# Pacing of the indirect row scatters that the GpSimd queue issues in both layers

A Trainium2 kernel in raw Bass, reviewed for correctness before it was run.

## The reference

~~~python
import numpy as np
import jax
import jax.numpy as jnp
def _softmax(x, axis=-1):
    return jax.nn.softmax(x, axis=axis)
def _gelu(x):
    return jax.nn.gelu(x, approximate=True)
def _silu(x):
    return jax.nn.silu(x)
def _sigmoid(x):
    return jax.nn.sigmoid(x)
def _layernorm(x, axis=-1, eps=1e-05):
    m = jnp.mean(x, axis=axis, keepdims=True)
    v = jnp.var(x, axis=axis, keepdims=True)
    return (x - m) / jnp.sqrt(v + eps)
def _scatter_add(tgt, idx, src, axis=0):
    return tgt.at[idx].add(src)
def _segment_sum(src, seg, n):
    return jax.ops.segment_sum(src, seg, n)
kernel_name = 'mk_adaln_ffn_d2_seqx_r8_b8562f'
def setup_inputs(seed: int=0):
    np.random.seed(seed)
    _w = jnp.asarray
    def _rec_inputs():
        import jax
        import jax.numpy as jnp
        _rk = jax.random.key(seed)
        x = -7.109e-05 + 0.9999 * jax.random.normal(jax.random.fold_in(_rk, 1), (128, 32, 128), jnp.float32)
        _lenS = 32 - jax.random.randint(jax.random.fold_in(_rk, 7), (128,), 0, max(1, 32 // 4) + 1, jnp.int32)
        _lenS2 = 32 - jax.random.randint(jax.random.fold_in(_rk, 8), (128,), 0, max(1, 32 // 4) + 1, jnp.int32)
        itok_B_0_15 = jax.random.randint(jax.random.fold_in(_rk, 11), (128,), 0, 16, jnp.int32)
        itok_B_0_8 = jax.random.randint(jax.random.fold_in(_rk, 12), (128,), 0, 9, jnp.int32)
        return (x, itok_B_0_15, itok_B_0_8)
    x, itok_B_0_15, itok_B_0_8 = _rec_inputs()
    def _L0_cond_setup():
        import jax, jax.numpy as jnp
        import numpy as np
        B, N, C_IN, C_OUT, S = (64, 128, 128, 128, 16)
        key = jax.random.key(seed)
        kx, ks, kw, kb = jax.random.split(key, 4)
        scale = 1.0 / np.sqrt(C_IN)
        x = jax.random.normal(kx, (B, N, C_IN), dtype=jnp.float32)
        subjects = jax.random.randint(ks, (B,), 0, S, dtype=jnp.int64)
        weights = jax.random.normal(kw, (S, C_IN, C_OUT), dtype=jnp.float32) * scale
        b = jax.random.normal(kb, (S, C_OUT), dtype=jnp.float32) * scale
        return {'x': x, 'subjects': subjects, 'weights': weights, 'b': b}
    _L0_cond_all = _L0_cond_setup()
    _L0_cond_in = {k: v for k, v in _L0_cond_all.items() if k in ('weights', 'b')}
    del _L0_cond_all
    def _L0_ffn_setup():
        import jax, jax.numpy as jnp
        import numpy as np
        E = 16
        H = 128
        F = 256
        TOP_K = 1
        B, S = (2, 128)
        key = jax.random.key(seed)
        ks = jax.random.split(key, 7)
        s = 0.02
        return {'hidden_states': jax.random.normal(ks[0], (B, S, H), jnp.float32), 'w_router': jax.random.normal(ks[1], (E, H), jnp.float32) * s, 'gate_up_proj': jax.random.normal(ks[2], (E, H, 2 * F), jnp.float32) * s, 'down_proj': jax.random.normal(ks[3], (E, F, H), jnp.float32) * s, 'w_gate': jax.random.normal(ks[4], (F, H), jnp.float32) * s, 'w_up': jax.random.normal(ks[5], (F, H), jnp.float32) * s, 'w_down': jax.random.normal(ks[6], (H, F), jnp.float32) * s}
    _L0_ffn_all = _L0_ffn_setup()
    _L0_ffn_in = {k: v for k, v in _L0_ffn_all.items() if k in ('w_router', 'gate_up_proj', 'down_proj', 'w_gate', 'w_up', 'w_down')}
    del _L0_ffn_all
    def _L1_cond_setup():
        import jax, jax.numpy as jnp
        import numpy as np
        LN_EPS = 1e-05
        key = jax.random.key(seed)
        ks = jax.random.split(key, 8)
        B, S, H, A, L = (32, 256, 128, 32, 10)
        return {'hidden_states': jax.random.normal(ks[0], (B, S, H), dtype=jnp.float32), 'language_ids': jax.random.randint(ks[1], (B,), 0, L, dtype=jnp.int64), 'W1': jax.random.normal(ks[2], (L, H, A), dtype=jnp.float32) * (1.0 / np.sqrt(H)), 'b1': jnp.zeros((L, A), dtype=jnp.float32), 'W2': jax.random.normal(ks[3], (L, A, H), dtype=jnp.float32) * (1.0 / np.sqrt(A)), 'b2': jnp.zeros((L, H), dtype=jnp.float32), 'gamma': jnp.ones((L, H), dtype=jnp.float32), 'beta': jnp.zeros((L, H), dtype=jnp.float32)}
    _L1_cond_all = _L1_cond_setup()
    _L1_cond_in = {k: v for k, v in _L1_cond_all.items() if k in ('W1', 'b1', 'W2', 'b2', 'gamma', 'beta')}
    del _L1_cond_all
    def _L1_ffn_setup():
        import math
        import jax, jax.numpy as jnp
        import numpy as np
        H = 128
        F = 512
        E = 8
        TOP_K = 2
        CAP_FACTOR = 1.25
        MIN_CAP = 4
        SHARED_SCALE = 0.1
        def _top2_gating(logits, capacity):
            N, nE = logits.shape
            gates = jax.nn.softmax(logits, axis=-1)
            idx1 = jnp.argmax(gates, axis=-1)
            mask1 = jax.nn.one_hot(idx1, nE, dtype=gates.dtype)
            idx2 = jnp.argmax(gates * (1.0 - mask1), axis=-1)
            mask2 = jax.nn.one_hot(idx2, nE, dtype=gates.dtype)
            pos1 = jnp.cumsum(mask1, axis=0) - mask1
            mask1 = mask1 * (pos1 < capacity)
            pos2 = jnp.cumsum(mask2, axis=0) - mask2 + jnp.sum(mask1, axis=0, keepdims=True)
            mask2 = mask2 * (pos2 < capacity)
            g1 = jnp.sum(gates * mask1, axis=-1)
            g2 = jnp.sum(gates * mask2, axis=-1)
            denom = jnp.maximum(g1 + g2, jnp.finfo(gates.dtype).eps)
            g1, g2 = (g1 / denom, g2 / denom)
            loc1 = jnp.sum(pos1 * mask1, axis=-1).astype(jnp.int32)
            loc2 = jnp.sum(pos2 * mask2, axis=-1).astype(jnp.int32)
            oh1 = jax.nn.one_hot(loc1, capacity, dtype=gates.dtype)
            oh2 = jax.nn.one_hot(loc2, capacity, dtype=gates.dtype)
            combine = (g1[:, None] * mask1)[:, :, None] * oh1[:, None, :] + (g2[:, None] * mask2)[:, :, None] * oh2[:, None, :]
            dispatch = (combine > 0).astype(gates.dtype)
            return (combine, dispatch)
        key = jax.random.key(seed)
        ks = jax.random.split(key, 10)
        s_h = 1.0 / math.sqrt(H)
        s_f = 1.0 / math.sqrt(F)
        return {'hidden_states': jax.random.normal(ks[0], (2, 256, H), jnp.float32), 'router_w': jax.random.uniform(ks[1], (H, E), jnp.float32, -s_h, s_h), 'w1': jax.random.uniform(ks[2], (E, H, F), jnp.float32, -s_h, s_h), 'b1': jax.random.uniform(ks[3], (E, F), jnp.float32, -s_h, s_h), 'w2': jax.random.uniform(ks[4], (E, F, H), jnp.float32, -s_f, s_f), 'b2': jax.random.uniform(ks[5], (E, H), jnp.float32, -s_f, s_f), 'sw1': jax.random.uniform(ks[6], (H, F), jnp.float32, -s_h, s_h), 'sb1': jax.random.uniform(ks[7], (F,), jnp.float32, -s_h, s_h), 'sw2': jax.random.uniform(ks[8], (F, H), jnp.float32, -s_f, s_f), 'sb2': jax.random.uniform(ks[9], (H,), jnp.float32, -s_f, s_f)}
    _L1_ffn_all = _L1_ffn_setup()
    _L1_ffn_in = {k: v for k, v in _L1_ffn_all.items() if k in ('router_w', 'w1', 'b1', 'w2', 'b2', 'sw1', 'sb1', 'sw2', 'sb2')}
    del _L1_ffn_all
    return {'x': x, 'itok_B_0_15': itok_B_0_15, 'itok_B_0_8': itok_B_0_8, 'L0_cond_weights': _L0_cond_in['weights'], 'L0_cond_b': _L0_cond_in['b'], 'L0_ffn_w_router': _L0_ffn_in['w_router'], 'L0_ffn_gate_up_proj': _L0_ffn_in['gate_up_proj'], 'L0_ffn_down_proj': _L0_ffn_in['down_proj'], 'L0_ffn_w_gate': _L0_ffn_in['w_gate'], 'L0_ffn_w_up': _L0_ffn_in['w_up'], 'L0_ffn_w_down': _L0_ffn_in['w_down'], 'L1_cond_W1': _L1_cond_in['W1'], 'L1_cond_b1': _L1_cond_in['b1'], 'L1_cond_W2': _L1_cond_in['W2'], 'L1_cond_b2': _L1_cond_in['b2'], 'L1_cond_gamma': _L1_cond_in['gamma'], 'L1_cond_beta': _L1_cond_in['beta'], 'L1_ffn_router_w': _L1_ffn_in['router_w'], 'L1_ffn_w1': _L1_ffn_in['w1'], 'L1_ffn_b1': _L1_ffn_in['b1'], 'L1_ffn_w2': _L1_ffn_in['w2'], 'L1_ffn_b2': _L1_ffn_in['b2'], 'L1_ffn_sw1': _L1_ffn_in['sw1'], 'L1_ffn_sb1': _L1_ffn_in['sb1'], 'L1_ffn_sw2': _L1_ffn_in['sw2'], 'L1_ffn_sb2': _L1_ffn_in['sb2']}
def reference(x, itok_B_0_15, itok_B_0_8, L0_cond_weights, L0_cond_b, L0_ffn_w_router, L0_ffn_gate_up_proj, L0_ffn_down_proj, L0_ffn_w_gate, L0_ffn_w_up, L0_ffn_w_down, L1_cond_W1, L1_cond_b1, L1_cond_W2, L1_cond_b2, L1_cond_gamma, L1_cond_beta, L1_ffn_router_w, L1_ffn_w1, L1_ffn_b1, L1_ffn_w2, L1_ffn_b2, L1_ffn_sw1, L1_ffn_sb1, L1_ffn_sw2, L1_ffn_sb2):
    import jax
    import jax.numpy as jnp
    def _L0_cond_ref(x, subjects, weights, b):
        import jax, jax.numpy as jnp
        import numpy as np
        B, N, C_IN, C_OUT, S = (64, 128, 128, 128, 16)
        w = weights[subjects]
        out = jnp.einsum('bnc,bcd->bnd', x, w)
        out = out + b[subjects][:, None, :]
        return out
    def _L0_ffn_ref(hidden_states, w_router, gate_up_proj, down_proj, w_gate, w_up, w_down):
        import jax, jax.numpy as jnp
        import numpy as np
        E = 16
        H = 128
        F = 256
        TOP_K = 1
        B, S = (2, 128)
        b, s, h = hidden_states.shape
        x = hidden_states.reshape(-1, h)
        logits = x @ w_router.T
        _, top_idx = jax.lax.top_k(logits, TOP_K)
        mask = jax.nn.one_hot(top_idx, E, dtype=logits.dtype).sum(axis=1)
        scores = jax.nn.sigmoid(logits) * mask
        masked_inputs = scores.T[:, :, None] * x[None, :, :]
        gate_up = jnp.einsum('eth,ehf->etf', masked_inputs, gate_up_proj)
        gate, up = jnp.split(gate_up, 2, axis=-1)
        expert_out = jnp.einsum('etf,efh->eth', up * jax.nn.silu(gate), down_proj)
        shared = jax.nn.silu(x @ w_gate.T) * (x @ w_up.T) @ w_down.T
        out = shared + expert_out.sum(axis=0)
        return out.reshape(b, s, h)
    def _L1_cond_ref(hidden_states, language_ids, W1, b1, W2, b2, gamma, beta):
        import jax, jax.numpy as jnp
        import numpy as np
        LN_EPS = 1e-05
        w1 = W1[language_ids]
        w2 = W2[language_ids]
        h = jnp.einsum('bsh,bha->bsa', hidden_states, w1) + b1[language_ids][:, None, :]
        h = jax.nn.relu(h)
        adapted = jnp.einsum('bsa,bah->bsh', h, w2) + b2[language_ids][:, None, :]
        x = hidden_states + adapted
        mean = jnp.mean(x, axis=-1, keepdims=True)
        var = jnp.mean(jnp.square(x - mean), axis=-1, keepdims=True)
        normed = (x - mean) * jax.lax.rsqrt(var + LN_EPS)
        return normed * gamma[language_ids][:, None, :] + beta[language_ids][:, None, :]
    def _L1_ffn_ref(hidden_states, router_w, w1, b1, w2, b2, sw1, sb1, sw2, sb2):
        import math
        import jax, jax.numpy as jnp
        import numpy as np
        H = 128
        F = 512
        E = 8
        TOP_K = 2
        CAP_FACTOR = 1.25
        MIN_CAP = 4
        SHARED_SCALE = 0.1
        def _top2_gating(logits, capacity):
            N, nE = logits.shape
            gates = jax.nn.softmax(logits, axis=-1)
            idx1 = jnp.argmax(gates, axis=-1)
            mask1 = jax.nn.one_hot(idx1, nE, dtype=gates.dtype)
            idx2 = jnp.argmax(gates * (1.0 - mask1), axis=-1)
            mask2 = jax.nn.one_hot(idx2, nE, dtype=gates.dtype)
            pos1 = jnp.cumsum(mask1, axis=0) - mask1
            mask1 = mask1 * (pos1 < capacity)
            pos2 = jnp.cumsum(mask2, axis=0) - mask2 + jnp.sum(mask1, axis=0, keepdims=True)
            mask2 = mask2 * (pos2 < capacity)
            g1 = jnp.sum(gates * mask1, axis=-1)
            g2 = jnp.sum(gates * mask2, axis=-1)
            denom = jnp.maximum(g1 + g2, jnp.finfo(gates.dtype).eps)
            g1, g2 = (g1 / denom, g2 / denom)
            loc1 = jnp.sum(pos1 * mask1, axis=-1).astype(jnp.int32)
            loc2 = jnp.sum(pos2 * mask2, axis=-1).astype(jnp.int32)
            oh1 = jax.nn.one_hot(loc1, capacity, dtype=gates.dtype)
            oh2 = jax.nn.one_hot(loc2, capacity, dtype=gates.dtype)
            combine = (g1[:, None] * mask1)[:, :, None] * oh1[:, None, :] + (g2[:, None] * mask2)[:, :, None] * oh2[:, None, :]
            dispatch = (combine > 0).astype(gates.dtype)
            return (combine, dispatch)
        B, S, h = hidden_states.shape
        x = hidden_states.reshape(-1, h)
        N = x.shape[0]
        capacity = min(max(MIN_CAP, math.ceil(TOP_K * CAP_FACTOR * N / E)), N)
        logits = x @ router_w
        combine, dispatch = _top2_gating(logits, capacity)
        expert_in = jnp.einsum('nec,nh->ech', dispatch, x)
        hmid = jax.nn.silu(jnp.einsum('ech,ehf->ecf', expert_in, w1) + b1[:, None, :])
        expert_out = jnp.einsum('ecf,efh->ech', hmid, w2) + b2[:, None, :]
        y = jnp.einsum('nec,ech->nh', combine, expert_out)
        shared = jax.nn.silu(x @ sw1 + sb1) @ sw2 + sb2
        out = y + SHARED_SCALE * shared
        return out.reshape(B, S, h)
    x = x + _L0_ffn_ref(_L0_cond_ref(x, itok_B_0_15, L0_cond_weights, L0_cond_b), L0_ffn_w_router, L0_ffn_gate_up_proj, L0_ffn_down_proj, L0_ffn_w_gate, L0_ffn_w_up, L0_ffn_w_down)
    x = x + _L1_ffn_ref(_L1_cond_ref(x, itok_B_0_8, L1_cond_W1, L1_cond_b1, L1_cond_W2, L1_cond_b2, L1_cond_gamma, L1_cond_beta), L1_ffn_router_w, L1_ffn_w1, L1_ffn_b1, L1_ffn_w2, L1_ffn_b2, L1_ffn_sw1, L1_ffn_sb1, L1_ffn_sw2, L1_ffn_sb2)
    return x
_drawn_inputs = setup_inputs
def setup_inputs(seed=0):
    import zlib
    import numpy as np
    out = dict(_drawn_inputs(seed))
    spreads = {'L1_cond_b1': (0.0, 2.0),
     'L1_cond_b2': (0.0, 2.0),
     'L1_cond_gamma': (1.0, 0.6),
     'L1_cond_beta': (0.0, 0.8)}
    factors = {'L0_cond_weights': 4.116,
     'L0_cond_b': 8.0,
     'L0_ffn_w_router': 8.0,
     'L0_ffn_gate_up_proj': 8.0,
     'L0_ffn_down_proj': 8.0,
     'L0_ffn_w_gate': 4.247,
     'L0_ffn_w_up': 4.282,
     'L0_ffn_w_down': 4.589,
     'L1_ffn_b1': 36.024,
     'L1_ffn_b2': 195.52,
     'L1_ffn_sw1': 24.592,
     'L1_ffn_sb1': 64.0,
     'L1_ffn_sw2': 23.552,
     'L1_ffn_sb2': 200.0,
     'L1_cond_W1': 8.0,
     'L1_cond_W2': 8.0,
     'L1_ffn_router_w': 8.0,
     'L1_ffn_w1': 8.0,
     'L1_ffn_w2': 8.0}
    for name, (base, spread) in spreads.items():
        noise = np.random.default_rng([zlib.crc32(name.encode()), seed]).standard_normal(out[name].shape)
        drawn = base * np.exp(spread * noise) if base else spread * noise
        out[name] = jnp.asarray(drawn.astype(out[name].dtype))
    for name, factor in factors.items():
        out[name] = (out[name] * factor).astype(out[name].dtype)
    return out
~~~

## The kernel before

This version passed the check below.

Parts that the change does not touch are left out, as marked.

~~~python
import concourse.bass as bass
from concourse import mybir
from contextlib import ExitStack
def adaln_moe_two_layers(
    nc: bass.Bass,
    x: bass.AP,
    subj: bass.AP,
    lang: bass.AP,
    c0_w: bass.AP,
    c0_b: bass.AP,
    f0_router: bass.AP,
    f0_gate_up: bass.AP,
    f0_down: bass.AP,
    f0_sh_gate: bass.AP,
    f0_sh_up: bass.AP,
    f0_sh_down: bass.AP,
    c1_w1: bass.AP,
    c1_b1: bass.AP,
    c1_w2: bass.AP,
    c1_b2: bass.AP,
    c1_gamma: bass.AP,
    c1_beta: bass.AP,
# ... lines 23 to 32 left out
):
# ... lines 34 to 37 left out
    ALU = mybir.AluOpType
    ACT = mybir.ActivationFunctionType
    AX = mybir.AxisListType
    ds = bass.ds
    P = 128
    T, H = x.shape
    B = subj.shape[1]
    S = T // B
    NSUB = c0_w.shape[0]
# ... lines 47 to 49 left out
    NLANG = c1_b2.shape[0]
    A = c1_w1.shape[1] // NLANG
    E1, _, F1 = f1_w1.shape
    C1 = F1 // P
    TOP_K = 2
    CAP = min(max(4, -(-TOP_K * 5 * T // (4 * E1))), T)
    SHARED_SCALE = 0.1
    LN_EPS = 1e-5
    BIG = 2.0 ** 120
    TINY = 1.1920929e-07
    NT = T // P
    G = 4
    NG = NT // G
    GB = G * P // S
    GP = G * P
    QB = P // S
    NBLK = NT + E0 - 1
    NBLKP = -(-NBLK // 4) * 4
    U = 2
    UP = U * P
    GPE = CAP // UP
    NQ = E1 * GPE
    ROW = H + 1
    FAR = 65536
    DROP = 16384
    HID = NLANG * A
    NCH = -(-HID // P)
    TAIL = HID - (NCH - 1) * P
    LASTK = TAIL + NLANG
    KROWS = [P] * (NCH - 1) + [LASTK]
    assert CAP % UP == 0 and TAIL % 32 == 0 and NG % 2 == 0 and E1 % 2 == 0 and GPE % 2 == 1
    rows0 = nc.dram_tensor("rows0", (NBLKP * P, ROW), fp32).ap()
    back0 = nc.dram_tensor("back0", (T, H), fp32).ap()
    rows1 = nc.dram_tensor("rows1", (E1 * CAP, ROW), fp32).ap()
    back1 = nc.dram_tensor("back1", (TOP_K * T, H), fp32).ap()
# ... lines 85 to 91 left out
    with ctx:
        def sb(name, shape, dt=fp32):
            return ctx.enter_context(nc.sbuf_tensor(name, shape, dt))
        def sem(name):
            return ctx.enter_context(nc.semaphore(name))
# ... lines 97 to 99 left out
        with ExitStack() as layer0:
            def sb0(name, shape, dt=fp32):
                return layer0.enter_context(nc.sbuf_tensor(name, shape, dt))
# ... lines 103 to 113 left out
        NX = GPE
# ... lines 115 to 173 left out
        RT = NT // 4
        assert RT % G == 0
        W = NT * E0
# ... lines 177 to 210 left out
        PS = [ctx.enter_context(nc.psum_tensor(f"PS{i}", [P, 512], fp32)) for i in range(8)]
# ... lines 212 to 247 left out
        scaled = sem("scaled")
        sc0 = sem("sc0")
        pe_gu = sem("pe_gu")
        sil_done = sem("sil_done")
# ... lines 252 to 280 left out
        b_xn = sem("b_xn")
        b_lg = sem("b_lg")
        b_lc = sem("b_lc")
        b_rk = sem("b_rk")
        b_bt = sem("b_bt")
        b_tk = sem("b_tk")
        ex_in = sem("ex_in")
        ex_out = sem("ex_out")
        mk1 = sem("mk1")
        pe_rank1 = sem("pe_rank1")
        slots1 = sem("slots1")
        codes0 = sem("codes0")
        codes1 = sem("codes1")
        sc1 = [[sem(f"sc1_{k}{h}") for h in range(2)] for k in range(2)]
        s_sp = sem("s_sp")
        s_gu = sem("s_gu")
        s_sl = sem("s_sl")
        s_dn = sem("s_dn")
        s_ac = sem("s_ac")
        gx_ld = [sem(f"gx_ld{k}") for k in range(NX)]
        gy_st = [sem(f"gy_st{k}") for k in range(2)]
        w_ld = [sem(f"w_ld{k}") for k in range(2)]
        wb_ld = [sem(f"wb_ld{k}") for k in range(2)]
        q_xt = sem("q_xt")
        q_xc = sem("q_xc")
        q_xl = sem("q_xl")
        w_sp = sem("w_sp")
        q_gu = sem("q_gu")
        q_sl = sem("q_sl")
        q_dn = sem("q_dn")
        q_oc = sem("q_oc")
        q_ix = sem("q_ix")
        fy_ld = [sem(f"fy_ld{g}") for g in range(NG)]
        f_sc = sem("f_sc")
        f_ac = sem("f_ac")
        o_st = sem("o_st")
        pool_turn = sem("pool_turn")
        block = ctx.enter_context(nc.Block())
        mm = nc.tensor.matmul
        def at(ap, i):
            return ap[i] if isinstance(i, int) else ap[ds(i, 1)].squeeze(0)
        def residual(ops, eng, n):
            eng.wait_ge(y0_ld[n % 4], 16 * (n // 4 + 1))
            a = acc[:, n * G:(n + 1) * G, :]
            ops.tensor_tensor(a, a, y0g[n % 4][:, :, :], ALU.add).then_inc(x1_done, 1)
        def split_rounds(n):
            done = [min(m + max(m + 1 - NG // 2, 0), E0 // 2) if m > 0 else 0 for m in (n - 1, n)]
            return range(*done)
        assert split_rounds(NG - 1).stop == E0 // 2
        def tile(buf, i):
            return buf[:, i * P:(i + 1) * P]
        @block.sync
        def _(sp):
            sp.dma_start(acc[:, 0:G, :], x_g[0]).then_inc(x_ld[0], 16)
            sp.dma_start(w0off[:, :], subj).then_inc(ld_small, 16)
            sp.dma_start(acc[:, G:2 * G, :], x_g[1]).then_inc(x_ld[1], 16)
            sp.dma_start(subjI[:, :], subj.partition_broadcast(NSUB)).then_inc(ld_tab, 16)
            sp.dma_start(langI[:, :], lang.partition_broadcast(NLANG)).then_inc(ld_tab, 16)
            for dst, src in ((c0bs[:, :], c0_b), (gam[:, :], c1_gamma), (bet[:, :], c1_beta),
                             (rt0[:, :], f0_router), (rt1[:, :], f1_router)):
                sp.dma_start(dst, src).then_inc(ld_tab, 16)
            for g in range(2, NG):
                sp.dma_start(acc[:, g * G:(g + 1) * G, :], x_g[g]).then_inc(x_ld[g], 16)
            sp.dma_start(shg[:, :], f0_sh_gate).then_inc(ld_sh0, 16)
            sp.dma_start(shu[:, :], f0_sh_up).then_inc(ld_sh0, 16)
            sp.dma_start(shd[:, :, :], f0_sh_down.rearrange("(c p) h -> p c h", p=P)).then_inc(ld_sh0, 16)
            sp.wait_ge(poolk, 3)
            zw = ROW * 4
            for r in range(0, NBLKP * P, P * 4):
                sp.dma_start(rows0[r:r + P * 4, :].rearrange("(p a) r -> p (a r)", p=P),
                             zrow[:, 0:zw]).then_inc(zero0, 16)
            sp.dma_start(w_dn[:, :].rearrange("p (e c h) -> p e c h", e=E0, c=C0),
                         f0_down.rearrange("e (c p) h -> p e c h", p=P)).then_inc(ld_dn, 16)
            for r in range(0, E1 * CAP, P * 4):
                sp.dma_start(rows1[r:r + P * 4, :].rearrange("(p a) r -> p (a r)", p=P),
                             zrow[:, 0:zw]).then_inc(zero1, 16)
            for r in range(0, TOP_K * T, P * 8):
                sp.dma_start(back1[r:r + P * 8, :].rearrange("(p a) h -> p (a h)", p=P),
                             zrow[:, 0:8 * H]).then_inc(zero1, 16)
            sp.wait_ge(dve_ready, 1)
            sp.dma_start(a_w1[:, 0:HID], c1_w1).then_inc(ld_l1, 16)
            for c in range(NCH - 1):
                sp.dma_start(a_w2[:, c, :], c1_w2[c * P:(c + 1) * P, :]).then_inc(ld_l1, 16)
                sp.dma_start(a_b1[:, c:c + 1], c1_b1[c * P:(c + 1) * P, :]).then_inc(ld_l1, 16)
            c = NCH - 1
            sp.dma_start(a_w2[0:TAIL, c, :], c1_w2[c * P:HID, :]).then_inc(ld_l1, 16)
            sp.dma_start(a_w2[TAIL:LASTK, c, :], c1_b2).then_inc(ld_l1, 16)
            sp.dma_start(a_b1[0:TAIL, c:c + 1], c1_b1[c * P:HID, :]).then_inc(ld_l1, 16)
            sp.dma_start(sw1[:, :], f1_sh_w1).then_inc(ld_l1, 16)
            sp.dma_start(sw2[:, :, :], f1_sh_w2.rearrange("(c p) h -> p c h", p=P)).then_inc(ld_l1, 16)
            sp.dma_start(sb1[:, :], f1_sh_b1).then_inc(ld_l1, 16)
            sp.dma_start(sb2[:, :], f1_sh_b2.partition_broadcast(P)).then_inc(ld_l1, 16)
            sp.wait_ge(pe_c, QB * NG)
            for r in range(E0 // 2):
                if r >= 2:
                    sp.wait_ge(g_lo, 2 * (r - 1))
                sp.dma_start(c0w[:, (r % 2) * 2 * F0x2:(r % 2 + 1) * 2 * F0x2].rearrange("p (e f) -> p e f", e=2),
                             f0_gate_up[2 * r:2 * r + 2].rearrange("e p f -> p e f")).then_inc(g_ld[r % 2], 16)
            def load_block(j, s, first=False):
                if not first:
                    sp.wait_ge(e_xt, j - 3)
                    sp.wait_ge(e_ix, j - 3)
                sp.dma_start(blk_x[s][:, :], at(rows0_b, j)).then_inc(bx_ld[s], 16)
            sp.wait_ge(sc0, 16 * NT)
            for j in range(4):
                load_block(j, j, first=True)
            with sp.Fori(0, NBLKP // 4 - 1) as it:
                for s in range(4):
                    load_block(it * 4 + (4 + s), s)
            for s in range(4):
                sp.wait_ge(by_st[s], 16 * (NBLKP // 4))
            for g in range(NG):
                if g >= 4:
                    sp.wait_ge(x1_done, g - 3)
                sp.dma_start(y0g[g % 4][:, :, :], back0_g[g]).then_inc(y0_ld[g % 4], 16)
            def load_weights(e, k, split=None):
                if split is not None:
                    sp.wait_ge(w_sp, split)
                sp.dma_start(w1r[k][:, :], at(f1_w1, e)).then_inc(w_ld[k], 16)
            def load_rest(e, k, free_at=None):
                if free_at is not None:
                    sp.wait_ge(q_oc, free_at)
                sp.dma_start(w2r[k][:, :, :], at(f1_w2, e).rearrange("(c p) h -> p c h", p=P)).then_inc(wb_ld[k], 16)
                sp.dma_start(b1r[k][:, :], at(f1_b1, e)).then_inc(wb_ld[k], 16)
                sp.dma_start(b2r[k][:, :], f1_b2[ds(e, 1), :].partition_broadcast(P)).then_inc(wb_ld[k], 16)
            def load_group(m, k, first=False):
                if not first:
                    sp.wait_ge(q_xt, m - (NX - 1))
                    sp.wait_ge(q_ix, m - (NX - 1))
                sp.dma_start(grp_x[k][:, :, :], at(rows1_q, m)).then_inc(gx_ld[k], 16)
            for e in range(2):
                load_weights(e, e)
                load_rest(e, e)
            for k in range(TOP_K):
                for h in range(2):
                    sp.wait_ge(sc1[k][h], 16 * (NT // 2))
            for m in range(NX):
                load_group(m, m, first=True)
            with sp.Fori(0, E1 // 2 - 1) as it:
                for u in range(2 * GPE):
                    load_group(it * (2 * GPE) + (NX + u), u % NX)
                    if u == 0:
                        load_weights(it * 2 + 2, 0, it * 4 + 2)
                    if u == GPE:
                        load_rest(it * 2 + 2, 0, it * (2 * GPE) + GPE)
                        load_weights(it * 2 + 3, 1, it * 4 + 4)
                    if u == 2 * GPE - 1:
                        load_rest(it * 2 + 3, 1, it * (2 * GPE) + 2 * GPE)
            for m in range(NX + (E1 // 2 - 1) * 2 * GPE, NQ):
                load_group(m, m % NX)
            for k in range(2):
                sp.wait_ge(gy_st[k], 16 * U * (NQ // 2))
            for g in range(NG):
                for k in range(TOP_K):
                    sp.dma_start(back[k][g][:, :, :], back1_g[k, g]).then_inc(fy_ld[g], 16)
            for g in range(NG):
                sp.wait_ge(f_ac, g + 1)
                sp.dma_start(out_g[g], acc[:, g * G:(g + 1) * G, :]).then_inc(o_st, 16)
            sp.wait_ge(o_st, 16 * NG)
        @block.gpsimd
        def _(pool):
            gp = nc.gpsimd
            gp.memset(ident[:, :], 0.0).then_inc(poolk, 1)
            pool.wait_ge(poolk, 1)
            gp.affine_select(out=ident[:, :], in_=ident[:, :], compare_op=ALU.not_equal, fill=1.0,
                             base=0, pattern=[[-1, P]], channel_multiplier=1).then_inc(poolk, 1)
            gp.memset(zrow[:, :], 0.0).then_inc(poolk, 1)
            gp.memset(tri[:, :], -1.0).then_inc(poolk, 1)
            gp.memset(ones_b[:, :], 1.0).then_inc(poolk, 1)
            gp.memset(rst[:, :], 1.0).then_inc(poolk, 1)
            gp.memset(rst1[:, :], 1.0).then_inc(poolk, 1)
            pool.wait_ge(poolk, 7)
            gp.affine_select(out=tri[:, :], in_=tri[:, :], compare_op=ALU.is_ge, fill=0.0,
                             base=0, pattern=[[-1, P]], channel_multiplier=1).then_inc(poolk, 1)
            gp.memset(rst[:, :].rearrange("p (e i) -> p e i", i=NT)[:, :, 0:1], 0.0).then_inc(poolk, 1)
            gp.memset(rst1[:, :].rearrange("p (e i) -> p e i", i=RT)[:, :, 0:1], 0.0).then_inc(poolk, 1)
            gp.iota(rowI[:, :], pattern=[[1, 1]], base=0, channel_multiplier=1).then_inc(poolk, 1)
            gp.iota(codes[:, :], pattern=[[-P, NT]], base=FAR, channel_multiplier=-1,
                    allow_small_or_imprecise_dtypes=True).then_inc(poolk, 1)
            gp.iota(revE[:, :], pattern=[[-1, E0]], base=E0, channel_multiplier=0,
                    allow_small_or_imprecise_dtypes=True).then_inc(poolk, 1)
            gp.iota(baseE[:, :], pattern=[[CAP, E1]], base=-DROP, channel_multiplier=0,
                    allow_small_or_imprecise_dtypes=True).then_inc(poolk, 1)
            gp.iota(jrow[:, :], pattern=[[P, NBLKP]], base=0, channel_multiplier=0,
                    allow_small_or_imprecise_dtypes=True).then_inc(poolk, 1)
            gp.iota(colL[:, 0:HID], pattern=[[1, NLANG], [0, A]], base=0, channel_multiplier=0,
                    allow_small_or_imprecise_dtypes=True).then_inc(poolk, 1)
            gp.iota(colL[:, HID:NCH * P], pattern=[[1, NCH * P - HID]], base=0, channel_multiplier=0,
                    allow_small_or_imprecise_dtypes=True).then_inc(poolk, 1)
            gp.memset(ones_f[:, :], 1.0).then_inc(poolk, 1)
            gp.memset(epsc[:, :], LN_EPS).then_inc(poolk, 1)
            pool.wait_ge(poolk, 19)
            gp.tensor_copy(disp[:, :, H:ROW], codes[:, :].unsqueeze(2)).then_inc(codes0, 1)
            pool.wait_ge(zero0, 16 * (NBLKP // 4))
            pool.wait_ge(codes0, 1)
            for t in range(NT):
                if t % (NT // 2) == 0:
                    pool.wait_ge(slots0, t // (NT // 2) + 1)
                if t % G == 0:
                    pool.wait_ge(scaled, t + G)
                gp.indirect_dma_start(rows0, bass.IndirectOffsetOnAxis(ap=slot[:, 0, t:t + 1], axis=0),
                                      disp[:, t, :], None, bounds_check=NBLKP * P - 1,
                                      oob_is_err=False).then_inc(sc0, 16)
            last_token = pool.to_reg(T - 1)
            with pool.Fori(0, NBLKP // 8) as it:
                for c in range(8):
                    s = c % 4
                    pool.wait_ge(e_oc, it * 8 + (c + 1))
                    pool.sem_inc(pool_turn)
                    gp.indirect_dma_start(back0, bass.IndirectOffsetOnAxis(ap=blk_i[c][:, 0:1], axis=0),
                                          blk_y[s][:, :], None, bounds_check=last_token,
                                          oob_is_err=False).then_inc(by_st[s], 16)
            pool.wait_ge(acc0, NG)
            pool.wait_ge(x1_done, 2)
            for n in range(2, NG):
                residual(gp, pool, n)
            pool.wait_ge(zero1, 16 * (E1 * CAP // (4 * P) + TOP_K * T // (8 * P)))
            HT = NT // 2
            for k in range(TOP_K):
                for t in range(NT):
                    if k == 0 and t % RT == 0:
                        pool.wait_ge(slots1, t // RT + 1)
                        pool.wait_ge(b_tk, (t + RT) // G)
                    if k == 1 and t == 0:
                        pool.wait_ge(slots1, NT // RT + 1)
                    gp.indirect_dma_start(rows1, bass.IndirectOffsetOnAxis(ap=slot[:, k, t:t + 1], axis=0),
                                          disp[:, t, :], None, bounds_check=E1 * CAP - 1,
                                          oob_is_err=False).then_inc(sc1[k][t // HT], 16)
                    if (k, t) in ((0, NT - 8), (1, HT - 8)):
                        h = k
                        pool.wait_ge(sc1[0][h], 16 * HT)
                        half = slice(h * HT, (h + 1) * HT)
                        gp.tensor_scalar(disp[:, half, H:ROW], codes[:, half].unsqueeze(2), float(-T), None,
                                         ALU.add).then_inc(codes1, 1)
                        pool.wait_ge(codes1, h + 1)
            last_row = pool.to_reg(TOP_K * T - 1)
            with pool.Fori(0, E1 // 2) as it:
                for v in range(2 * GPE):
                    k = v % 2
                    pool.wait_ge(q_oc, it * (2 * GPE) + (v + 1))
                    pool.sem_inc(pool_turn)
                    for u in range(U):
                        gp.indirect_dma_start(back1, bass.IndirectOffsetOnAxis(ap=grp_i[v % NX][:, u:u + 1], axis=0),
                                              grp_y[k][:, u, :], None, bounds_check=last_row,
                                              oob_is_err=False).then_inc(gy_st[k], 16)
        @block.scalar
        def _(eng):
            sc = nc.scalar
            def cp(dst, src):
                return sc.activation(dst, src, ACT.Copy)
            eng.dma_start(c0w[:, :].rearrange("p (s h) -> p s h", s=NSUB),
                          c0_w.rearrange("s p h -> p s h")).then_inc(ld_c0w, 16)
            eng.preload_act_table(ACT.Sigmoid)
            def copy_x(n):
                eng.wait_ge(pe_xt, n + 1)
                cp(xT[n % 2][:, :], PS[0][:, :]).then_inc(xT_done, 1)
            copy_x(0)
            for n in range(NG + 1):
                if n < NG:
                    if n + 1 < NG:
                        copy_x(n + 1)
                    for b in range(2):
                        eng.wait_ge(pe_c, QB * n + b + 1)
                        cp(condS[b * S:(b + 1) * S, :, :],
                           PS[1 + b][0:S, :].rearrange("p (i h) -> p i h", h=H)).then_inc(condA, 1)
                if n >= 1:
                    eng.wait_ge(pe_tok, n)
                    cp(disp[:, (n - 1) * G:n * G, 0:H],
                       PS[7][:, :].rearrange("p (i h) -> p i h", h=H)).then_inc(tok_done, 1)
            eng.wait_ge(mx0, 1)
            sc.activation(score[:, :], m1[:, :], ACT.Sigmoid).then_inc(sg0, 1)
            eng.preload_act_table(ACT.Silu)
            eng.wait_ge(sg0, 1)
            eng.wait_ge(tok_done, NG)
            for n in range(NG):
                for c in range(C0):
                    eng.wait_ge(pe_gu, 2 * C0 * n + 2 * c + 1)
                    if n >= 1:
                        eng.wait_ge(act_done, C0 * (n - 1) + c + 1)
                    sc.activation(sil[:, c, :], PS[2 * c][:, :], ACT.Silu).then_inc(sil_done, 1)
                for t in range(n * 2 * G, min((n + 1) * 2 * G, NT)):
                    sc.activation(disp[:, t, 0:H], disp[:, t, 0:H], ACT.Copy,
                                  scale=score[:, t:t + 1]).then_inc(scaled, 1)
                for r in split_rounds(n):
                    eng.wait_ge(g_ld[r % 2], 16 * (r // 2 + 1))
                    for e in (2 * r, 2 * r + 1):
                        cp(w_guh[:, e * F0x2:(e + 1) * F0x2],
                           c0w[:, e % 4 * F0x2:(e % 4 + 1) * F0x2]).then_inc(g_hi, 1)
            def copy_xT(j, k):
                eng.wait_ge(e_xt, j + 1)
                cp(blk_xh[k][:, :], PS[5 + k][:, 0:P]).then_inc(e_xc, 1)
            def silu(j, k):
                eng.wait_ge(e_gu, j + 1)
                sc.activation(blk_s[k][:, :], PS[k][:, 0:F0], ACT.Silu).then_inc(e_sl, 1)
            def copy_aT(j, k):
                eng.wait_ge(e_ta, j + 1)
                cp(blk_aT[k][:, :], PS[2 + k][:, 0:F0]).then_inc(e_at, 1)
            def act_stage(j, k, first=False, last=False):
                if not last:
                    copy_xT(j + 1, 1 - k)
                silu(j, k)
                if not first:
                    copy_aT(j - 1, 1 - k)
            copy_xT(0, 0)
            for j in range(4):
                act_stage(j, j % 2, first=j == 0)
            with eng.Fori(0, NBLKP // 4 - 2) as it:
                for s in range(4):
                    act_stage(it * 4 + (4 + s), s % 2)
            for j in range(NBLKP - 4, NBLKP):
                act_stage(j, j % 2, last=j == NBLKP - 1)
            copy_aT(NBLKP - 1, (NBLKP - 1) % 2)
            eng.wait_ge(ld_l1, 16 * (2 * (NCH - 1) + 8))
            def copy_x1(n):
                eng.wait_ge(b_xt, n + 1)
                cp(xh[n % 2][:, :], PS[0][:, :]).then_inc(b_xc, 1)
            def copy_rows(m):
                eng.wait_ge(b_bt, m + 1)
                cp(disp[:, m * G:(m + 1) * G, 0:H],
                   PS[6][:, :].rearrange("p (i h) -> p i h", h=H)).then_inc(b_tk, 1)
            def shared1_silu(n):
                for c in range(C1):
                    eng.wait_ge(s_gu, C1 * n + c + 1)
                    eng.wait_ge(b_w2, NG)
                    if n >= 2:
                        eng.wait_ge(s_dn, n - 1)
                    sc.activation(act[n % 2][:, c, :], PS[c][:, :], ACT.Silu,
                                  bias=sb1[:, c:c + 1]).then_inc(s_sl, 1)
            copy_x1(0)
            for n in range(NG + 2):
                if n + 1 < NG:
                    copy_x1(n + 1)
                if n < NG:
                    for c in range(NCH):
                        eng.wait_ge(b_w1, NCH * n + c + 1)
                        if n >= 2:
                            eng.wait_ge(b_w2, n - 1)
                        sc.activation(act[n % 2][0:KROWS[c], c, :], PS[1 + c][0:KROWS[c], :], ACT.Relu,
                                      bias=a_b1[0:KROWS[c], c:c + 1]).then_inc(b_rl, 1)
                if 1 <= n < NG + 1:
                    k = (n - 1) % 2
                    eng.wait_ge(b_var, n)
                    sc.activation(rstd[k][:, :], mv[:, :, 1], ACT.Sqrt, bias=epsc[:, :]).then_inc(b_std, 1)
                if n == NG + 1:
                    shared1_silu(0)
                if 3 <= n:
                    copy_rows(n - 3)
                if 1 <= n < NG + 1:
                    eng.wait_ge(b_nb, n)
                    for i in range(G):
                        ins = sc.activation(nrm[k][:, i, :], nrm[k][:, i, :], ACT.Identity,
                                            scale=rstd[k][:, i:i + 1], bias=nmr[k][:, i:i + 1])
                    ins.then_inc(b_nm, 1)
                if n == NG:
                    eng.preload_act_table(ACT.Silu)
            copy_rows(NG - 1)
            eng.wait_ge(ex_in, 1)
            sc.activation(t1[:, 0:NT * E1], t1[:, 0:NT * E1], ACT.Exp).then_inc(ex_out, 1)
            eng.preload_act_table(ACT.Silu)
            for n in range(1, NG):
                shared1_silu(n)
            def q_copy(q, k):
                eng.wait_ge(q_xt, q + 1)
                cp(xh[k][:, 0:UP], PS[0][:, 0:UP]).then_inc(q_xc, 1)
            def q_silu(q, k, e, biases=None):
                if biases is not None:
                    eng.wait_ge(wb_ld[e], biases)
                for c in range(C1):
                    if c % 2 == 0:
                        eng.wait_ge(q_gu, q * (C1 // 2) + (c // 2 + 1))
                    sc.activation(act[k][:, c, 0:UP], PS[1 + k * (C1 // 2) + c // 2][:, (c % 2) * UP:(c % 2 + 1) * UP],
                                  ACT.Silu, bias=b1r[e][:, c:c + 1]).then_inc(q_sl, 1)
            def q_stage(q, b, it48=0, last=False):
                if not last:
                    q_copy(q + 1, (b + 1) % 2)
                q_silu(q, b % 2, b // GPE % 2,
                       it48 + (b // (2 * GPE) + 1) * 48 if b % GPE == 0 else None)
            q_copy(0, 0)
            q_stage(0, 0)
            with eng.Fori(0, E1 // 2 - 1) as it:
                for u in range(2 * GPE):
                    q_stage(it * (2 * GPE) + (1 + u), 1 + u, it * 48)
            for q in range(1 + (E1 // 2 - 1) * 2 * GPE, NQ):
                q_stage(q, q, last=q == NQ - 1)
            for g in range(NG):
                eng.wait_ge(fy_ld[g], 16 * TOP_K)
                for i in range(G):
                    ins = sc.activation(back[1][g][:, i, :], back[1][g][:, i, :], ACT.Copy,
                                        scale=wk[:, 1, g * G + i:g * G + i + 1])
                ins.then_inc(f_sc, 1)
        @block.vector
        def _(dve):
            v = nc.vector
            chain = [0]
            def link(ins):
                chain[0] += 1
                ins.then_inc(dch, 1)
                dve.wait_ge(dch, chain[0])
            def bc(ap, shape):
                return ap.to_broadcast(shape)
            v.memset(a_w1[:, HID:NCH * P], 0.0)
            link(v.memset(w_at[:, :, :], 0))
            v.memset(a_b1[TAIL:LASTK, NCH - 1:NCH], 1.0).then_inc(dve_ready, 1)
            dve.wait_ge(ld_small, 16)
            v.tensor_scalar(w0off[:, :], w0off[:, :], float(H), None, ALU.mult).then_inc(off_ready, 1)
            dve.wait_ge(poolk, 19)
            link(v.tensor_copy(rowF[:, :], rowI[:, :]))
            link(v.tensor_scalar(other[:, :], colL[:, :], rowF[0:NLANG, :], -BIG, ALU.not_equal, ALU.mult))
            dve.wait_ge(ld_tab, 16 * 7)
            link(v.tensor_scalar(hot0[:, :], subjI[:, :], rowF[0:NSUB, :], None, ALU.is_equal))
            link(v.tensor_scalar(hot1[:, :], langI[:, :], rowF[0:NLANG, :], None, ALU.is_equal))
            link(v.tensor_copy(hot1b[:, :], hot1[:, :]))
            v.engine_nop().then_inc(dve_ready, 1)
            def first_max(vals, ne, keys, out, i0, n):
                shape = [P, n, ne]
                w3 = lambda a: a[:, i0 * ne:(i0 + n) * ne].rearrange("p (i e) -> p i e", e=ne)
                top, best = m1[:, i0:i0 + n], m3[:, i0:i0 + n]
                link(v.tensor_reduce(top, w3(vals), AX.X, ALU.max))
                link(v.tensor_tensor(w3(keys), w3(vals), bc(top.unsqueeze(2), shape), ALU.is_equal))
                link(v.tensor_tensor(w3(keys), w3(keys), bc(revE[:, E0 - ne:E0].unsqueeze(1), shape), ALU.mult))
                link(v.tensor_reduce(best, w3(keys), AX.X, ALU.max))
                link(v.tensor_tensor(out, w3(keys), bc(best.unsqueeze(2), shape), ALU.is_equal))
            te = lambda a, ne: a.rearrange("p (i e) -> p i e", e=ne)
            et = lambda a, n: a.rearrange("p (e i) -> p e i", i=n)
            by_t = lambda a, n: a.rearrange("p (e i) -> p i e", i=n)
            for n in range(NG + 1):
# ... lines 707 to 754 left out
            HN = NT // 2
# ... lines 756 to 816 left out
            WE = NT * E1
# ... lines 818 to 1001 left out
        def _(pe):
# ... lines 1003 to 1158 left out
            WE = NT * E1
# ... lines 1160 to 1313 left out
def kernel(**inputs):
# ... lines 1315 to 1354 left out
    args = [nc.dram_tensor(f"in_{k}", a.shape, mybir.dt.from_np(a.dtype), kind="ExternalInput").ap()
            for k, a in arrays.items()]
    res = nc.dram_tensor("out_x", (nb * ns, h), mybir.dt.float32, kind="ExternalOutput").ap()
# ... lines 1358 to 1361 left out
~~~

## The change

The change bounds how many indirect scatters from `disp` into `rows0` and `rows1` are outstanding on the GpSimd software DMA queue. Before each scatter from the third on, GpSimd waits until the scatter semaphore shows all but one of the scatters issued so far. About two scatters are then in flight at once instead of a whole half or layer. The existing semaphores `sc0` and `sc1[k][h]` are reused, and the final waits on the sync engine are unchanged.

~~~diff
--- before.py
+++ after.py
@@ -477,8 +477,10 @@
                 if t % (NT // 2) == 0:
                     pool.wait_ge(slots0, t // (NT // 2) + 1)
                 if t % G == 0:
                     pool.wait_ge(scaled, t + G)
+                if t >= 2:
+                    pool.wait_ge(sc0, 16 * (t - 1))
                 gp.indirect_dma_start(rows0, bass.IndirectOffsetOnAxis(ap=slot[:, 0, t:t + 1], axis=0),
                                       disp[:, t, :], None, bounds_check=NBLKP * P - 1,
                                       oob_is_err=False).then_inc(sc0, 16)
             last_token = pool.to_reg(T - 1)
@@ -502,8 +504,10 @@
                         pool.wait_ge(slots1, t // RT + 1)
                         pool.wait_ge(b_tk, (t + RT) // G)
                     if k == 1 and t == 0:
                         pool.wait_ge(slots1, NT // RT + 1)
+                    if t % HT >= 2:
+                        pool.wait_ge(sc1[k][t // HT], 16 * (t % HT - 1))
                     gp.indirect_dma_start(rows1, bass.IndirectOffsetOnAxis(ap=slot[:, k, t:t + 1], axis=0),
                                           disp[:, t, :], None, bounds_check=E1 * CAP - 1,
                                           oob_is_err=False).then_inc(sc1[k][t // HT], 16)
                     if (k, t) in ((0, NT - 8), (1, HT - 8)):
~~~

## The check

The check is the build for the chip, then a run in the instruction-level simulator with its race detector on. The run must end, and the outputs must be finite and agree with the reference within bounds. The ways it can end:

A. it passes
B. a data race: two accesses to the same memory (SBUF, PSUM or DRAM) that nothing orders, a PSUM bank conflict among them
C. a semaphore race: a wait that different increments can meet, or an increment or clear that is not ordered with a wait and can change what the wait sees
D. deadlock or hang: instructions wait on each other for ever, whether the build finds the cycle, the simulator stops, or the run times out
E. NaN or inf turns up in an output or on the way
F. wrong values: finite, but they differ from the reference by more than the check allows
G. a read of memory that was never written or still holds another tile's data, or an access out of bounds
H. the build refuses the kernel: no space, an operand or instruction that the hardware rules do not allow, or a check of the builder such as low-precision accumulation
I. the chip stops the program with an error

## The review, before the run

Sizes: T = 4096, so NT = 32, NG = 8, HT = 16, RT = 8. NBLKP = 48, CAP = 1280, NQ = 40. The edit adds no buffer, operand or DMA. It adds 30 waits in layer 0 and 14 in each of four halves in layer 1.

**Deadlock.** Before scatter t, GpSimd has issued t scatters on `sc0`, so it can reach 16·t, and the new wait asks for 16·(t−1). In layer 1, `t % HT` scatters of that half have been issued on `sc1[k][t // HT]`, and the wait asks for 16·(t % HT − 1). Both are reachable from DMAs already started, which need nothing further from GpSimd. Safe.

**Totals.** The sync engine still waits for `16 * NT` on `sc0` and `16 * (NT // 2)` on each `sc1[k][h]`. The increments are 32 and 16 DMAs of 16 each, unchanged. `sc1[k][h]` starts afresh for each half, and `t % HT` restarts with it. Safe.

**Memory.**
- `disp` is read by the scatters. In layer 0 it is ready through `pool.wait_ge(scaled, t + G)` and `codes0`.
- In layer 1 it is ready through `slots1` and `b_tk`.
- The code column is rewritten only after `pool.wait_ge(sc1[0][h], 16 * HT)`. All 16 scatters of that half have been issued by then, so the count is complete.
- `rows0` zeroing is ordered by `zero0` at 16·12, which matches 48·128/512 = 12 DMAs.
- `zero1` counts 20 + 8 DMAs, which also matches.

No memory access relies on the new waits, so they create no data race and change no value.

**Build, shapes, numerics.** `HT` is defined before the second loop uses it. All wait values are Python integers. Nothing numeric changes.

**Semaphore meaning: the place that deserves the least trust.** Take layer 0 at t = 2. Scatters 0 and 1 have both been started with `.then_inc(sc0, 16)`, and nothing made scatter 1 wait for scatter 0. GpSimd then executes `pool.wait_ge(sc0, 16)`. The value 16 can come from scatter 0 alone, from scatter 1 alone, or from a mixture such as 9 + 7.

At t = 3 the wait is for 32 with three scatters issued, which any two of them can provide. Every later trip repeats this: the threshold is 16 below the total already issued. In layer 1, `pool.wait_ge(sc1[k][t // HT], 16 * (t % HT - 1))` has the same form in each half.

Issue order on one queue does not close this. The Trainium skill's page "DMA: Bandwidth & Descriptors" says a DMA spreads over up to 16 engines that finish independently. It warns that two in-flight DMAs sharing a semaphore can satisfy a wait early with increments from the later one, and asks for one semaphore per in-flight slot.

The rest of the kernel follows that rule. `x_ld[g]`, `fy_ld[g]`, `bx_ld[s]`, `by_st[s]` and `y0_ld[n % 4]` are split by group or slot. `sc1` is split into halves so that the mid-loop wait at `16 * HT` is a full count. Shared semaphores such as `ld_tab`, `zero0`, `ld_l1` and `o_st` are waited on at their totals. The new waits are the only visible DMA waits at a partial count with two DMAs in flight.

The ambiguity would not corrupt data here, since only pacing depends on it. A detector that checks semaphore order will still object, because the wait does not identify which DMA finished. It would pass only if the detector treats completions on the GpSimd queue as ordered. Two alternating semaphores indexed by t % 2, each waited on at its full count, would give the same window without ambiguity.

Chances: A 22%, B 2%, C 71%, D 2%, E 0.5%, F 1%, G 0.5%, H 0.5%, I 0.5%.

Forecast: C

## The result

The version failed with a semaphore race.

~~~text
SemaphoreRace: Pool (I-474) waits for semaphore $145 sc0 >= 16, which can be met by Pool (I-468) (incremented it to 16) and also by Pool (I-471) (incremented it to 32): on hardware the wait may pass after either.
~~~

## The repair

A later version passed the same check. Against the failing version:

~~~diff
--- before.py
+++ after.py
@@ -240,19 +240,19 @@
         pe_tok = sem("pe_tok")
         tok_done = sem("tok_done")
         mx0 = sem("mx0")
         sg0 = sem("sg0")
         mk0 = sem("mk0")
         pe_rank0 = sem("pe_rank0")
         slots0 = sem("slots0")
         blocks0 = sem("blocks0")
         scaled = sem("scaled")
-        sc0 = sem("sc0")
+        sc0 = [sem(f"sc0{k}") for k in range(2)]
         pe_gu = sem("pe_gu")
         sil_done = sem("sil_done")
         act_done = sem("act_done")
         pe_dn = sem("pe_dn")
         acc0 = sem("acc0")
         bx_ld = [sem(f"bx_ld{s}") for s in range(4)]
         by_st = [sem(f"by_st{s}") for s in range(4)]
         e_xt = sem("e_xt")
         e_xc = sem("e_xc")
@@ -285,19 +285,19 @@
         b_bt = sem("b_bt")
         b_tk = sem("b_tk")
         ex_in = sem("ex_in")
         ex_out = sem("ex_out")
         mk1 = sem("mk1")
         pe_rank1 = sem("pe_rank1")
         slots1 = sem("slots1")
         codes0 = sem("codes0")
         codes1 = sem("codes1")
-        sc1 = [[sem(f"sc1_{k}{h}") for h in range(2)] for k in range(2)]
+        sc1 = [[[sem(f"sc1_{k}{h}{b}") for b in range(2)] for h in range(2)] for k in range(2)]
         s_sp = sem("s_sp")
         s_gu = sem("s_gu")
         s_sl = sem("s_sl")
         s_dn = sem("s_dn")
         s_ac = sem("s_ac")
         gx_ld = [sem(f"gx_ld{k}") for k in range(NX)]
         gy_st = [sem(f"gy_st{k}") for k in range(2)]
         w_ld = [sem(f"w_ld{k}") for k in range(2)]
         wb_ld = [sem(f"wb_ld{k}") for k in range(2)]
@@ -375,19 +375,20 @@
                 if r >= 2:
                     sp.wait_ge(g_lo, 2 * (r - 1))
                 sp.dma_start(c0w[:, (r % 2) * 2 * F0x2:(r % 2 + 1) * 2 * F0x2].rearrange("p (e f) -> p e f", e=2),
                              f0_gate_up[2 * r:2 * r + 2].rearrange("e p f -> p e f")).then_inc(g_ld[r % 2], 16)
             def load_block(j, s, first=False):
                 if not first:
                     sp.wait_ge(e_xt, j - 3)
                     sp.wait_ge(e_ix, j - 3)
                 sp.dma_start(blk_x[s][:, :], at(rows0_b, j)).then_inc(bx_ld[s], 16)
-            sp.wait_ge(sc0, 16 * NT)
+            for k in range(2):
+                sp.wait_ge(sc0[k], 16 * (NT // 2))
             for j in range(4):
                 load_block(j, j, first=True)
             with sp.Fori(0, NBLKP // 4 - 1) as it:
                 for s in range(4):
                     load_block(it * 4 + (4 + s), s)
             for s in range(4):
                 sp.wait_ge(by_st[s], 16 * (NBLKP // 4))
             for g in range(NG):
                 if g >= 4:
@@ -407,19 +408,20 @@
                 if not first:
                     sp.wait_ge(q_xt, m - (NX - 1))
                     sp.wait_ge(q_ix, m - (NX - 1))
                 sp.dma_start(grp_x[k][:, :, :], at(rows1_q, m)).then_inc(gx_ld[k], 16)
             for e in range(2):
                 load_weights(e, e)
                 load_rest(e, e)
             for k in range(TOP_K):
                 for h in range(2):
-                    sp.wait_ge(sc1[k][h], 16 * (NT // 2))
+                    for b in range(2):
+                        sp.wait_ge(sc1[k][h][b], 16 * (NT // 4))
             for m in range(NX):
                 load_group(m, m, first=True)
             with sp.Fori(0, E1 // 2 - 1) as it:
                 for u in range(2 * GPE):
                     load_group(it * (2 * GPE) + (NX + u), u % NX)
                     if u == 0:
                         load_weights(it * 2 + 2, 0, it * 4 + 2)
                     if u == GPE:
                         load_rest(it * 2 + 2, 0, it * (2 * GPE) + GPE)
@@ -473,22 +475,22 @@
             gp.tensor_copy(disp[:, :, H:ROW], codes[:, :].unsqueeze(2)).then_inc(codes0, 1)
             pool.wait_ge(zero0, 16 * (NBLKP // 4))
             pool.wait_ge(codes0, 1)
             for t in range(NT):
                 if t % (NT // 2) == 0:
                     pool.wait_ge(slots0, t // (NT // 2) + 1)
                 if t % G == 0:
                     pool.wait_ge(scaled, t + G)
                 if t >= 2:
-                    pool.wait_ge(sc0, 16 * (t - 1))
+                    pool.wait_ge(sc0[t % 2], 16 * (t // 2))
                 gp.indirect_dma_start(rows0, bass.IndirectOffsetOnAxis(ap=slot[:, 0, t:t + 1], axis=0),
                                       disp[:, t, :], None, bounds_check=NBLKP * P - 1,
-                                      oob_is_err=False).then_inc(sc0, 16)
+                                      oob_is_err=False).then_inc(sc0[t % 2], 16)
             last_token = pool.to_reg(T - 1)
             with pool.Fori(0, NBLKP // 8) as it:
                 for c in range(8):
                     s = c % 4
                     pool.wait_ge(e_oc, it * 8 + (c + 1))
                     pool.sem_inc(pool_turn)
                     gp.indirect_dma_start(back0, bass.IndirectOffsetOnAxis(ap=blk_i[c][:, 0:1], axis=0),
                                           blk_y[s][:, :], None, bounds_check=last_token,
                                           oob_is_err=False).then_inc(by_st[s], 16)
@@ -499,26 +501,28 @@
             pool.wait_ge(zero1, 16 * (E1 * CAP // (4 * P) + TOP_K * T // (8 * P)))
             HT = NT // 2
             for k in range(TOP_K):
                 for t in range(NT):
                     if k == 0 and t % RT == 0:
                         pool.wait_ge(slots1, t // RT + 1)
                         pool.wait_ge(b_tk, (t + RT) // G)
                     if k == 1 and t == 0:
                         pool.wait_ge(slots1, NT // RT + 1)
-                    if t % HT >= 2:
-                        pool.wait_ge(sc1[k][t // HT], 16 * (t % HT - 1))
+                    h, i = t // HT, t % HT
+                    if i >= 2:
+                        pool.wait_ge(sc1[k][h][i % 2], 16 * (i // 2))
                     gp.indirect_dma_start(rows1, bass.IndirectOffsetOnAxis(ap=slot[:, k, t:t + 1], axis=0),
                                           disp[:, t, :], None, bounds_check=E1 * CAP - 1,
-                                          oob_is_err=False).then_inc(sc1[k][t // HT], 16)
+                                          oob_is_err=False).then_inc(sc1[k][h][i % 2], 16)
                     if (k, t) in ((0, NT - 8), (1, HT - 8)):
                         h = k
-                        pool.wait_ge(sc1[0][h], 16 * HT)
+                        for b in range(2):
+                            pool.wait_ge(sc1[0][h][b], 16 * (HT // 2))
                         half = slice(h * HT, (h + 1) * HT)
                         gp.tensor_scalar(disp[:, half, H:ROW], codes[:, half].unsqueeze(2), float(-T), None,
                                          ALU.add).then_inc(codes1, 1)
                         pool.wait_ge(codes1, h + 1)
             last_row = pool.to_reg(TOP_K * T - 1)
             with pool.Fori(0, E1 // 2) as it:
                 for v in range(2 * GPE):
                     k = v % 2
                     pool.wait_ge(q_oc, it * (2 * GPE) + (v + 1))
~~~

## Why

**The fault.** The change adds this wait in the layer 0 scatter loop, before every scatter from the third on:

`pool.wait_ge(sc0, 16 * (t - 1))`

All the scatters of that loop end in `.then_inc(sc0, 16)`. When the wait before scatter t runs, t scatters have been started, which together will bring `sc0` to 16·t. The wait asks for 16·(t−1), one scatter less than the total. A count below the total does not say which scatters it came from.

**From the lines to the message.** On trips 0 and 1 the condition `if t >= 2:` is false, so both scatters are issued with no wait on `sc0` between them. On trip 2 the threshold is 16·(2−1) = 16.

That is the only GpSimd wait on `sc0` for 16, so it is I-474. Only the scatters of trips 0 and 1 come before it on that semaphore, so they are I-468 and I-471. In the simulated run the first raised `sc0` to 16 and the second to 32. Nothing orders their completions, so either could supply the 16, and the message says exactly that.

The later trips have the same form: at trip 3 three scatters are issued and 32 is asked for, and so on. In layer 1, `pool.wait_ge(sc1[k][t // HT], 16 * (t % HT - 1))` has the same arithmetic inside each half. The message names only `sc0`, so whether the tool would also report the layer 1 waits is not run.

The version before the change passed. It waited on `sc0` and `sc1[k][h]` only at totals: `16 * NT`, `16 * (NT // 2)` and `16 * HT`. A total can be reached in only one way, by every scatter finishing.

**The repair.** `sc0` becomes two semaphores, and scatter t increments `sc0[t % 2]`. The wait becomes `pool.wait_ge(sc0[t % 2], 16 * (t // 2))`. Before scatter t, exactly t // 2 scatters have been issued on that semaphore. The threshold is therefore its full count so far.

Scatter t−2 and every earlier one of the same parity must have finished before scatter t starts. Each semaphore then has at most one scatter in flight, and only scatter t−1 can still be running beside scatter t. Layer 1 gets the same treatment with `sc1[k][h][i % 2]` and `16 * (i // 2)`. This is a cure of the race: each wait now identifies what finished. The window of two scatters holds in layer 0 and among the scatters of one half in layer 1. The first two scatters of a half wait for none of the half before, so up to four can be in flight after a change of half.

The other edited lines keep the totals right after the split.
- The sync engine waits for `16 * (NT // 2)` on each `sc0[k]`, which is 16 scatters.
- It waits for `16 * (NT // 4)` on each `sc1[k][h][b]`, which is 8 scatters.
- GpSimd's wait before rewriting the code column becomes `16 * (HT // 2)` on both parities, again 8 scatters each.

These do not remove the race themselves, but the split needs them. The line `h, i = t // HT, t % HT` only names indices. No edit in the repair is unrelated.

**Not settled.** The evidence does not show whether removing the early waits from layer 0 alone would have passed.

## On a chip

The ambiguity is real on the chip: the Trainium skill's page "DMA: Bandwidth & Descriptors" says a DMA's engines finish independently, and that a wait on a semaphore shared by two DMAs in flight can pass on increments of the later one. By the code shown no wrong data should follow, because every reader of `rows0` and `rows1` and the rewrite of the code column wait at totals. What is lost is the pacing: the 16 increments still missing may be spread over several unfinished scatters, and nothing shown says whether that weaker bound does harm.

## The review in hindsight

The forecast was right, and the deciding step was counting at t = 2: "The value 16 can come from scatter 0 alone, from scatter 1 alone, or from a mixture such as 9 + 7." The message gives the same wait and the same two incrementers. The review also separated the harmless memory side from the meaning of the semaphore, so it did not stop at "create no data race and change no value". Its proposed alternation on t % 2 at full counts is the form that later passed.

One point was left short. It said "only pacing depends on it" without working out that the pacing bound itself fails: the 16 missing increments need not belong to one scatter, so more than two may be unfinished. The threshold formula together with the 9 + 7 mixture would have shown that.

## What to carry to other kernels

When a change adds a wait on a semaphore that several DMAs already increment, count how many of them can be in flight at the wait. If more than one can be, and the threshold is below the total issued so far, check whether different DMAs can meet it; coming from one queue does not rule that out. To keep a window of N in flight, use N semaphores in rotation and wait on each at its full count before the next DMA that increments it; where a fresh set of semaphores starts, check what is still in flight on the old set. Then adjust every older wait on the original semaphore to the new totals.
